# A change to a kernel

A Trainium2 kernel in raw Bass. Each change is traced through the code before it is run; then its result is given, and at the end why.

## The inputs

From the reference program:

~~~python
kernel_name = 'mk_adaln_ffn_d1_seqx_r8_8c658a'
~~~

The reference program's inputs, by name, type and shape:

~~~text
x: float32 [8, 128, 512]
condB_coeff: float32 [8]
mask_Bx4096x4096_ik1: int32 [8, 512, 512]
L0_cond_W: float32 [512, 512]
L0_cond_b: float32 [512]
L0_ffn_gate_w: float32 [16, 512]
L0_ffn_bias: float32 [16]
L0_ffn_Wg: float32 [16, 256, 512]
L0_ffn_Wu: float32 [16, 256, 512]
L0_ffn_Wd: float32 [16, 512, 256]
L0_ffn_Sg: float32 [256, 512]
L0_ffn_Su: float32 [256, 512]
L0_ffn_Sd: float32 [512, 256]
~~~

## The kernel

This version passes the check below. Parts that the changes do not touch are left out, as marked.

~~~python
from contextlib import ExitStack
import concourse.bass as bass
from concourse import mybir
F32 = mybir.dt.float32
F32R = mybir.dt.float32r
BF16 = mybir.dt.bfloat16
I32 = mybir.dt.int32
U32 = mybir.dt.uint32
ALU = mybir.AluOpType
ACT = mybir.ActivationFunctionType
AX_X = mybir.AxisListType.X
P = 128
LOG_P = 7
# ... lines 14 to 19 stand in the diff
        "ident": P, "before": P, "ones": P, "column": P, "slot": n_slots, "power": n_slots,
        "expert": E, "upto": E * E, "below": E * E, "run": E + 2, "token1": 1, "trash": 1,
    }
def adaln_ffn(nc, xT, x, coeff, mask, WT, bias_cond, gateT, bias_gate, WguT, WdT, SguT, SdT, consts, out):
    n_tiles = xT.shape[0]
    H = x.shape[2]
    KH = H // P
    E = gateT.shape[2]
    KI = WdT.shape[2]
    I = KI * P
    NT = n_tiles * P
# ... lines 31 to 33 left out
    NS = 2 * WORD_BITS
    assert MAX_SLOTS <= NS
    SH = n_tiles
    with ExitStack() as ctx:
        def sb(name, shape, dt=F32):
            return ctx.enter_context(nc.sbuf_tensor(name, shape, dt))
        def bank(name):
            return ctx.enter_context(nc.psum_tensor(name, [P, 512], F32))
        def sem(name):
            return ctx.enter_context(nc.semaphore(name))
        h_rows = nc.dram_tensor("h_rows", [NT, ROW], F32, kind="Internal").ap()
        sums = nc.dram_tensor("sums", [NT + P, H], F32, kind="Internal").ap()
        raw_gu = [sb(f"raw_gu{i}", [P, KH, 2 * I]) for i in range(2)]
        raw_d = [sb(f"raw_d{i}", [P, KI, H]) for i in range(2)]
        gu_hi = sb("gu_hi", [P, 2, KH, 2 * I], F32R)
        gu_lo = sb("gu_lo", [P, 2, KH, 2 * I], F32R)
        d_hi = sb("d_hi", [P, 2, KI, H], F32R)
        d_lo = sb("d_lo", [P, 2, KI, H], F32R)
        raw_mask = sb("raw_mask", [P, 2, KH * H], I32)
        sign = [sb(f"sign{i}", [P, KH, H], F32R) for i in range(2)]
        raw_xT = [sb(f"raw_xT{i}", [P, KH, P]) for i in range(2)]
        xT_hi = [sb(f"xT_hi{i}", [P, KH, P], F32R) for i in range(2)]
        xT_lo = [sb(f"xT_lo{i}", [P, KH, P], F32R) for i in range(2)]
        h_nat = [sb(f"h_nat{i}", [P, H]) for i in range(2)]
        hT_hi = sb("hT_hi", [P, n_tiles, KH, P], F32R)
        hT_lo = sb("hT_lo", [P, n_tiles, KH, P], F32R)
        b_cond = sb("b_cond", [P, H])
        c_col = sb("c_col", [P, n_tiles])
# ... lines 62 to 68 left out
        k_all = sb("k_all", [P, sum(layout.values())])
        const, at = {}, 0
# ... lines 71 to 75 left out
        column_b = sb("column_b", [P, P], BF16)
        slot_b = sb("slot_b", [P, NS, E], BF16)
        raw_gate = sb("raw_gate", [P, KH, E])
        gate_hi = sb("gate_hi", [P, KH, E], F32R)
        gate_lo = sb("gate_lo", [P, KH, E], F32R)
        b_gate = sb("b_gate", [P, E])
# ... lines 82 to 97 stand in the diff
        nt_f = sb("nt_f", [P, E])
        end_f = sb("end_f", [P, E])
        base_f = sb("base_f", [P, E])
        active = sb("active", [P, E])
        active_e = sb("active_e", [P, E])
        rank = sb("rank", [P, E])
# ... lines 104 to 114 left out
        hot_e = sb("hot_e", [P, NS, E], BF16)
        AV = sb("AV", [P, n_tiles, 2, NS, E], BF16)
        found = sb("found", [P, NS])
        pad = sb("pad", [P, NS])
        take_i = sb("take_i", [P, NS], U32)
        give_i = sb("give_i", [P, NS], U32)
# ... lines 121 to 156 stand in the diff
        s_xnat = [sem(f"xnat{i}") for i in range(2)]
        s_yst = [sem(f"yst{i}") for i in range(2)]
# ... lines 159 to 166 stand in the diff
            def step(s):
                if s + 1 < MIN_SLOTS:
                    inner(s)
                    step(s + 1)
                elif s + 1 == MAX_SLOTS:
                    last(s)
# ... lines 173 to 184 left out
        class Next:
# ... lines 186 to 195 left out
            def branch(self, s, split, keep):
                is_next, odd, _ = self.at[s]
                with self.eng.If(is_next > 0):
                    with self.eng.If(odd > 0):
                        split(0)
                    with self.eng.Else():
                        split(1)
                with self.eng.Else():
                    keep()
            def split(self, s, done, counted, n, split):
                def keep():
# ... lines 207 to 213 stand in the diff
            def tile_in(t):
                if t >= 2:
                    sp.wait_ge(s_xhi, t - 1)
                    sp.wait_ge(s_xlo, t - 1)
                    sp.wait_ge(s_sign, t - 1)
# ... lines 219 to 239 stand in the diff
                    .then_inc(done[i], 16)
            def run_in(e1, i):
# ... lines 242 to 249 stand in the diff
                sp.wait_ge(s_guhi, 2 * (s + 1))
                sp.wait_ge(s_gulo, 2 * (s + 1))
                load(e1, i, raw_gu, WguT, s_rawgu)
                sp.wait_ge(s_dhi, s + 1)
                sp.wait_ge(s_dlo, s + 1)
                load(e1, i, raw_d, WdT, s_rawd)
            def slot(s):
# ... lines 257 to 266 left out
            sp.wait_ge(s_done, 1)
            sp.dma_start(out.rearrange("t p h -> (t p) h"), sums[0:NT, :]).then_inc(s_out, 16)
            sp.wait_ge(s_out, 16)
        def gather(pool, s):
            if s >= AHEAD:
                pool.wait_ge(s_xgT, s - AHEAD + 1)
                pool.wait_ge(s_cwsel, s - AHEAD + 1)
            pool.indirect_dma_start(xg[s % AHEAD][:], None, h_rows, bass.IndirectOffsetOnAxis(ap=take_i[:, s:s + 1], axis=0))\
# ... lines 275 to 296 stand in the diff
            pool.wait_ge(s_xhi, n_tiles)
# ... lines 298 to 315 stand in the diff
            def scatter(s):
                pool.wait_ge(s_yex, s + 1)
                if s:
                    pool.wait_ge(s_scat, 16 * s)
                pool.indirect_dma_start(sums, bass.IndirectOffsetOnAxis(ap=give_i[:, s:s + 1], axis=0), y[s % 2][:], None,
                                        compute_op=ALU.add).then_inc(s_scat, 16)
# ... lines 322 to 324 left out
            def halves(eng, i, s):
                eng.wait_ge(s_dhi, s + 1)
                eng.tensor_tensor(d_lo[:, i], raw_d[i][:], d_hi[:, i], ALU.subtract).then_inc(s_dlo, 1)
# ... lines 328 to 335 left out
            def last(s):
# ... lines 337 to 340 left out
                if s + 1 < MAX_SLOTS:
                    pool.wait_ge(s_gath[(s + 1) % AHEAD], 16 * ((s + 1) // AHEAD + 1))
                pool.wait_ge(s_scat, 16 * (s + 1))
                pool.sem_inc(s_done, 1)
# ... lines 345 to 374 stand in the diff
                    act.wait_ge(s_zT, m - 1)
                act.activation(silu[m % 2][:], ps_a[m % 2][:, 0:I], ACT.Silu).then_inc(s_silu, 1)
            def zT_hi_of(m):
                act.wait_ge(s_zT, m + 1)
                if m >= 2:
                    act.wait_ge(s_down, m - 1)
                act.copy(zT_hi[m % 2][:], ps_z[:, 0:I]).then_inc(s_zhi, 1)
            for m in range(SH):
# ... lines 383 to 389 stand in the diff
                    act.wait_ge(s_rawd[0], 16)
                    act.copy(d_hi[:, 0], raw_d[0][:]).then_inc(s_dhi, 1)
            def row_hi(s):
                act.wait_ge(s_xgT, s + 1)
                act.wait_ge(s_up, SH + s - 1)
                act.copy(xT_hi[s % 2][:], ps_t[s % 2][:]).then_inc(s_xghi, 1)
            def weighted(s):
                act.wait_ge(s_down, SH + s + 1)
                act.wait_ge(s_cwsel, s + 1)
                if s < 2:
                    act.wait_ge(s_yst[s % 2], 16 * (SH // 2))
                else:
                    act.wait_ge(s_scat, 16 * (s - 1))
# ... lines 403 to 405 left out
            def d_high(s):
                def split(i):
                    act.wait_ge(s_rawd[i], after.loads(s - 1))
                    act.wait_ge(s_down, SH + s - 1)
                    act.copy(d_hi[:, i], raw_d[i][:]).then_inc(s_dhi, 1)
                after.split(s - 1, s_dhi, s, 1, split)
            def high(s):
# ... lines 413 to 416 left out
                def split(i):
                    act.wait_ge(s_rawgu[i], after.loads(s))
                    act.wait_ge(s_up, SH + s)
                    act.copy(gu_hi[:, i, PIECES[0]], raw_gu[i][:, PIECES[0]]).then_inc(s_guhi, 1)
                    others()
                    act.copy(gu_hi[:, i, PIECES[1]], raw_gu[i][:, PIECES[1]]).then_inc(s_guhi, 1)
                    row_hi(s + 1)
# ... lines 424 to 435 left out
            def last(s):
# ... lines 437 to 446 left out
        def _(dve):
            step = [0]
            def link(ins):
                step[0] += 1
                ins.then_inc(s_dve, 1)
            def linked():
                dve.wait_ge(s_dve, step[0])
# ... lines 454 to 515 stand in the diff
            def zT_lo_of(m):
                dve.wait_ge(s_zhi, m + 1)
                if m >= 2:
                    dve.wait_ge(s_down, m - 1)
                dve.tensor_tensor(zT_lo[m % 2][:], ps_z[:, 0:I], zT_hi[m % 2][:], ALU.subtract).then_inc(s_zlo, 1)
            def shared_out(m):
                dve.wait_ge(s_down, m + 1)
                dve.wait_ge(s_xnat[m % 2], 16 * (m // 2 + 1))
                dve.wait_ge(s_hst[m % 2], 16 * (n_tiles // 2))
# ... lines 525 to 554 stand in the diff
                                       const["run"].unsqueeze(2).broadcast_to(by_r), ALU.is_equal))
                link(dve.scalar_tensor_tensor(last_run[:], active[:, E - 1:E], -1.0, rank[:, E - 1:E], ALU.add, ALU.add))
                linked()
                link(dve.tensor_tensor(at_run, at_run, active_e[:].unsqueeze(1).broadcast_to(by_r), ALU.mult))
                link(dve.memset(first[:, 0:1], 1.0))
                link(dve.tensor_tensor(first[:, 1:NS], run_f[:, 1:NS], run_f[:, 0:NS - 1], ALU.not_equal))
                link(dve.tensor_copy(run_i[:], run_f[0:1, :]))
                linked()
                link(dve.tensor_reduce(runs_f[:], at_run, AX_X, ALU.add))
                link(dve.tensor_scalar(run_odd[:], run_i[:], 1, None, ALU.bitwise_and))
# ... lines 565 to 570 stand in the diff
                linked()
                chain(dve.tensor_tensor(flags[0:1], flags[0:1], const["power"][0:1].unsqueeze(1).broadcast_to([1, 2, NS]), ALU.mult))
# ... lines 573 to 631 stand in the diff
                    dve.wait_ge(s_cwsel, s)
                dve.tensor_tensor_reduce(cw_row[:], xg[s % AHEAD][:, H:ROW], hot_e[:, s, :], 1.0, 0.0, ALU.mult, ALU.add,
                                         cw_col[:, s:s + 1]).then_inc(s_cwsel, 1)
# ... lines 635 to 640 stand in the diff
                def piece(i, n):
                    dve.wait_ge(s_guhi, 2 * (s + 1) + n + 1)
                    p = PIECES[n]
                    dve.tensor_tensor(gu_lo[:, i, p], raw_gu[i][:, p], gu_hi[:, i, p], ALU.subtract).then_inc(s_gulo, 1)
                def split(i):
                    dve.wait_ge(s_up, SH + s)
                    piece(i, 0)
                    zT_lo_of(SH + s - 1)
                    piece(i, 1)
                    row_lo(s + 1)
                def keep():
                    dve.wait_ge(s_gulo, 2 * (s + 1))
                    dve.sem_inc(s_gulo, 2)
# ... lines 654 to 662 left out
            def last(s):
# ... lines 664 to 669 left out
        def _(pe):
            def product(dst, pairs, which=None):
                n = len(pairs)
                for i in which or range(n):
                    lhs, rhs = pairs[i]
                    last = pe.matmul(dst, lhs, rhs, start=(i == 0), stop=(i == n - 1))
                return last
            def three(lhi, llo, rhi, rlo, chunks):
                return [(lhs[:, k], rhs(k)) for lhs, rhs in ((lhi, rhi), (lhi, rlo), (llo, rhi)) for k in range(chunks)]
            def fixed(w, *at):
# ... lines 680 to 692 stand in the diff
                pe.wait_ge(s_h, 2 * (t + 1))
                pe.wait_ge(s_small, 16 * N_SMALL)
                if t >= 2:
                    pe.wait_ge(s_hTlo, t - 1)
                for k in range(KH):
                    last = pe.transpose(ps_t[t % 2][:, k * P:(k + 1) * P], h_nat[t % 2][:, k * P:(k + 1) * P], const["ident"])
                last.then_inc(s_hT, 1)
            def gate(t):
# ... lines 701 to 707 stand in the diff
                    cond(t)
                if 1 <= t <= n_tiles:
                    turn(t - 1)
                if t >= 2:
                    gate(t - 2)
            UP = 3 * KH
            THIRDS = [range(0, UP // 3), range(UP // 3, 2 * UP // 3), range(2 * UP // 3, UP)]
# ... lines 715 to 719 left out
            def up(m, pairs, part):
                if part == 0 and m >= 2:
                    pe.wait_ge(s_zmul, m - 1)
                last = product(ps_a[m % 2][:], pairs, THIRDS[part])
                if part == 2:
# ... lines 725 to 730 stand in the diff
                    last = pe.transpose(ps_z[:, k * P:(k + 1) * P], silu[m % 2][:, k * P:(k + 1) * P], const["ident"])
                last.then_inc(s_zT, 1)
            def down(m, dh, dl):
                s = m - SH
                pe.wait_ge(s_zhi, m + 1)
                if s >= 0:
                    pe.wait_ge(s_dhi, s + 1)
                if 2 <= m < SH + 2:
                    pe.wait_ge(s_ysh, m - 1)
                elif m >= SH + 2:
                    pe.wait_ge(s_yex, m - SH - 1)
                pairs = three(zT_hi[m % 2], zT_lo[m % 2], dh, dl, KI)
                product(ps_b[m % 2][:], pairs, range(0, KI))
                if s >= 0:
                    pe.wait_ge(s_dlo, s + 1)
                product(ps_b[m % 2][:], pairs, range(KI, 2 * KI))
# ... lines 747 to 755 stand in the diff
                    pe.matmul(ps_g[:, (t + 1) * E:n_tiles * E], ones_r[:], sel[:, t:t + 1, :].broadcast_to([P, n, E]),
                              start=(t == 0), stop=False, skip_group_check=True)
                pe.matmul(ps_g[:, 0:n_tiles * E], before_r[:], flat, start=False, stop=True, skip_group_check=True)
                pe.matmul(ps_g[:, n_tiles * E:n_tiles * E + E], ones_r[:], sel_all[:], start=True, stop=True,
# ... lines 760 to 765 stand in the diff
                last.then_inc(s_list, 1)
            def turn_rows(s):
                pe.wait_ge(s_gath[s % AHEAD], 16 * (s // AHEAD + 1))
                if s >= 2:
                    pe.wait_ge(s_xglo, s - 1)
                for k in range(KH):
                    last = pe.transpose(ps_t[s % 2][:, k * P:(k + 1) * P], xg[s % AHEAD][:, k * P:(k + 1) * P], const["ident"])
# ... lines 773 to 785 stand in the diff
                if m == SH - 1:
                    turn_rows(0)
# ... lines 788 to 795 stand in the diff
            odd_words = flag_words(pe, 1)
            def run_weights(s):
                odd = flag(odd_words, s)
                g = pe.snap(odd * (KH * 2 * I), min_val=0, max_val=KH * 2 * I)
                d = pe.snap(odd * (KI * H), min_val=0, max_val=KI * H)
# ... lines 801 to 805 left out
            def begin(s):
                gu_w, d_of[s] = run_weights(s)
                m = SH + s
                pairs = up_pairs(m, *gu_w)
                pe.wait_ge(s_guhi, 2 * (s + 1))
# ... lines 811 to 824 left out
            def last(s):
# ... lines 826 to 874 left out
~~~

## The check

Each version is built for the chip and then run in the instruction-level simulator with its race detector on. The run must end, and the outputs must be finite and agree with the reference within bounds. A version can fail by a data race, a semaphore race, a deadlock, NaN or inf, wrong values, a read of memory that it has not written, or a refusal by the build. The simulator fills memory that was never written with NaN and refuses most reads of bytes that still belong to an earlier tile. The race detector takes semaphore waits and drains, with what follows from them, as order. Queue order serves between TensorE's matmuls and transposes, except in the row-tile case below; on another engine it does not order a compute instruction's write after an earlier compute instruction's read, whatever the distance. It also counts as data races, when nothing orders them, two engines on one PSUM bank and 32-partition quadrant, reads included; two matmuls from different row tiles of one tiling mode into one bank and quadrant; and two Pool instructions in which different Q7 cores both read or both write the same 16 partitions, the cores being counted from each operand's start partition. A wait on an engine's compute instruction covers its earlier compute instructions. Most reads of SBUF or PSUM bytes last written under another tensor's name are refused, padding included.

## Change 1, to the kernel above

~~~diff
--- before.py
+++ after.py
@@ -14,6 +14,7 @@
 TOPK = 4
 WORD_BITS = 24
 AHEAD = 3
+PAIR = 2
 MARK = 64
 def const_layout(E, n_slots):
     return {
@@ -82,16 +83,16 @@
         scores = sb("scores", [P, n_tiles, E])
         top8 = sb("top8", [P, n_tiles, 8])
         idx8 = sb("idx8", [P, n_tiles, 8], U32)
-        idxf = sb("idxf", [P, n_tiles, 8])
+        idxf = sb("idxf", [P, PAIR, 8])
+        hot = sb("hot", [P, PAIR, E, TOPK])
         wsum = sb("wsum", [P, n_tiles])
         winv = sb("winv", [P, n_tiles])
-        wk = sb("wk", [P, n_tiles, TOPK])
         cw = sb("cw", [P, n_tiles, E])
         sel = sb("sel", [P, n_tiles, E], F32R)
         sel_all = sb("sel_all", [P, E], F32R)
         pos_i = sb("pos_i", [P, n_tiles * E], I32)
         sl_i = sb("sl_i", [P, n_tiles * E], I32)
-        col_f = sb("col_f", [P, n_tiles, E])
+        col_b = sb("col_b", [P, n_tiles, E], BF16)
         sl_f = sb("sl_f", [P, n_tiles, E])
         sl_b = sb("sl_b", [P, n_tiles, E], BF16)
         nt_i = sb("nt_i", [P, E], I32)
@@ -121,36 +122,37 @@
         cw_row = sb("cw_row", [P, E])
         cw_col = sb("cw_col", [P, MAX_SLOTS])
         scratch = raw_mask[:].rearrange("p a b -> p (a b)")
-        B = [scratch[:, i * NT // 2:(i + 1) * NT // 2].bitcast(BF16).rearrange("p (t c) -> p t c", t=n_tiles)
-             for i in range(2)]
         def part(start, *shape):
             n = 1
             for d in shape:
                 n *= d
             v = scratch[:, start:start + n].bitcast(F32)
-            if len(shape) == 2:
-                return v.rearrange("p (a b) -> p a b", a=shape[0])
-            return v.rearrange("p (a b c) -> p a b c", a=shape[0], b=shape[1])
-        hot = part(0, n_tiles, E, TOPK)
-        hotw = part(n_tiles * E * TOPK, n_tiles, E, TOPK)
+            return v.rearrange("p (a b) -> p a b", a=shape[0])
         ended = part(0, NS, E)
         ended_a = part(NS * E, NS, E)
         begun = part(2 * NS * E, NS, E)
         tri = part(3 * NS * E, E, E)
         at_run = part(3 * NS * E, E + 2, E)
+        at = 3 * NS * E + (E + 2) * E
+        B = [scratch[:, at + i * NT // 2:at + (i + 1) * NT // 2].bitcast(BF16).rearrange("p (t c) -> p t c", t=n_tiles)
+             for i in range(2)]
         ps_a = [bank(f"ps_a{i}") for i in range(2)]
         ps_b = [bank(f"ps_b{i}") for i in range(2)]
         ps_t = [bank(f"ps_t{i}") for i in range(2)]
         ps_z = bank("ps_z")
         ps_g = bank("ps_g")
-        (s_small, s_wst0, s_wst1, s_whi, s_wlo, s_xhi, s_xlo, s_sign, s_cond, s_h, s_hT, s_hThi, s_hTlo,
+        ps_gate = [ps_g, ps_z]
+        PIECES = [slice(0, KH // 2), slice(KH // 2, KH)]
+        (s_small, s_wst, s_whi, s_wlo, s_xhi, s_xlo, s_sign, s_cond, s_h, s_hT, s_hThi, s_hTlo,
          s_gate, s_gwhi, s_gwlo, s_sig, s_cw, s_cwst, s_sel, s_pos, s_words, s_dve, s_B, s_list, s_idx,
          s_up, s_silu, s_zmul, s_zT, s_zhi, s_zlo, s_down, s_ysh, s_yex, s_trash,
-         s_guhi, s_gulo, s_dhi, s_dlo, s_xgT, s_xghi, s_xglo, s_cwsel, s_scat, s_done, s_out, s_const) = [
+         s_guhi, s_gulo, s_dhi, s_dlo, s_xgT, s_xghi, s_xglo, s_cwsel, s_scat, s_done, s_out, s_bias, s_eq, s_av,
+         s_ranked, s_hot) = [
             sem(n) for n in (
-                "small wst0 wst1 whi wlo xhi xlo sign cond h hT hThi hTlo gate gwhi gwlo sig cw cwst sel pos "
+                "small wst whi wlo xhi xlo sign cond h hT hThi hTlo gate gwhi gwlo sig cw cwst sel pos "
                 "words dve B list idx up silu zmul zT zhi zlo down ysh yex trash guhi gulo dhi dlo xgT xghi xglo "
-                "cwsel scat done out const").split()]
+                "cwsel scat done out bias eq av ranked hot").split()]
+        s_w = [sem(f"w{i}") for i in range(len(PIECES))]
         s_xT = [sem(f"xT{i}") for i in range(2)]
         s_hst = [sem(f"hst{i}") for i in range(2)]
         s_mask = [sem(f"mask{i}") for i in range(2)]
@@ -159,8 +161,10 @@
         s_rawgu = [sem(f"rawgu{i}") for i in range(2)]
         s_rawd = [sem(f"rawd{i}") for i in range(2)]
         s_gath = [sem(f"gath{i}") for i in range(AHEAD)]
-        N_SMALL = 5
-        lists_after = {m: range(4 * (m - 1), 4 * m) for m in range(1, 5)}
+        N_SMALL = 3
+        N_SPLIT = 5
+        SPLIT_AT = SH - 2
+        lists_after = {3: range(0, 3), 4: range(3, 7), 5: range(7, 12), 6: range(12, E)}
         def slots(eng, inner, last):
             eng.wait_ge(s_words, 1)
             count = eng.value_load(words[0:1, 0:1], min_val=MIN_SLOTS, max_val=MAX_SLOTS)
@@ -207,7 +211,6 @@
                     self.eng.wait_ge(done, counted)
                     self.eng.sem_inc(done, n)
                 self.branch(s, split, keep)
-        PIECES = [slice(0, KH // 2), slice(KH // 2, KH)]
         block = ctx.enter_context(nc.Block())
         @block.sync
         def _(sp):
@@ -219,21 +222,23 @@
                 sp.dma_start(raw_xT[t % 2][:], xT[t]).then_inc(s_xT[t % 2], 16)
                 sp.dma_start(raw_mask[:, t % 2, :], mask[t].rearrange("p k n -> p (k n)")).then_inc(s_mask[t % 2], 16)
             sp.dma_start(raw_xT[0][:], xT[0]).then_inc(s_xT[0], 16)
-            sp.dma_start(raw_gu[0][:], WT).then_inc(s_wst0, 16)
+            for p, done in zip(PIECES, s_w):
+                sp.dma_start(raw_gu[0][:, p], WT[:, p]).then_inc(done, 16)
             sp.dma_start(raw_mask[:, 0, :], mask[0].rearrange("p k n -> p (k n)")).then_inc(s_mask[0], 16)
-            for dst, src in ((b_cond[:], bias_cond), (c_col[:], coeff), (raw_gate[:], gateT), (b_gate[:], bias_gate),
-                             (k_all[:], consts)):
+            sp.dma_start(b_cond[:], bias_cond).then_inc(s_bias, 16)
+            sp.dma_start(c_col[:], coeff).then_inc(s_bias, 16)
+            tile_in(1)
+            for dst, src in ((raw_gate[:], gateT), (b_gate[:], bias_gate), (k_all[:], consts)):
                 sp.dma_start(dst, src).then_inc(s_small, 16)
-            tile_in(1)
             for t in range(n_tiles):
                 if t + 2 < n_tiles:
                     tile_in(t + 2)
                 if t == 3:
-                    sp.dma_start(raw_gu[1][:], SguT).then_inc(s_wst1, 16)
-                    sp.dma_start(raw_d[1][:], SdT).then_inc(s_wst1, 16)
+                    sp.dma_start(raw_gu[1][:], SguT).then_inc(s_wst, 16)
+                    sp.dma_start(raw_d[1][:], SdT).then_inc(s_wst, 16)
                 sp.wait_ge(s_h, 2 * (t + 1))
                 sp.dma_start(h_rows[t * P:(t + 1) * P, 0:H], h_nat[t % 2][:]).then_inc(s_hst[t % 2], 16)
-            sp.wait_ge(s_cw, 1)
+            sp.wait_ge(s_cw, n_tiles)
             sp.dma_start(h_rows.rearrange("(t p) c -> p t c", p=P)[:, :, H:ROW], cw[:]).then_inc(s_cwst, 16)
             def load(e1, i, raw, weights, done):
                 sp.dma_start(raw[i][:], weights[bass.ds(e1 - 1, 1), :, :, :].rearrange("e p k n -> (e p) k n"))\
@@ -242,8 +247,8 @@
                 load(e1, i, raw_gu, WguT, s_rawgu)
                 load(e1, i, raw_d, WdT, s_rawd)
             sp.wait_ge(s_words, 1)
-            sp.wait_ge(s_whi, 2)
-            sp.wait_ge(s_wlo, 2)
+            sp.wait_ge(s_whi, N_SPLIT)
+            sp.wait_ge(s_wlo, N_SPLIT)
             for r in range(2):
                 run_in(sp.value_load(runs_i[0:1, r:r + 1], min_val=1, max_val=E), r)
             def next_but_one(s, i, e1):
@@ -275,22 +280,12 @@
                 .then_inc(s_gath[s % AHEAD], 16)
         @block.gpsimd
         def _(pool):
-            def split_lo(s):
-                pool.wait_ge((s_wst0, s_wst1)[s], 16 * (1 + s))
-                pool.wait_ge(s_whi, s + 1)
-                last = pool.tensor_tensor(gu_lo[:, s], raw_gu[s][:], gu_hi[:, s], ALU.subtract)
-                if s:
-                    last = pool.tensor_tensor(d_lo[:, s], raw_d[s][:], d_hi[:, s], ALU.subtract)
-                last.then_inc(s_wlo, 1)
-            split_lo(0)
             for t in range(n_tiles):
                 pool.wait_ge(s_mask[t % 2], 16 * (t // 2 + 1))
                 if t >= 2:
                     pool.wait_ge(s_cond, t - 1)
                 pool.tensor_scalar(sign[t % 2][:], raw_mask[:, t % 2, :], 2, -1, ALU.mult, ALU.add).then_inc(s_sign, 1)
-                if t == 5:
-                    split_lo(1)
-            pool.wait_ge(s_small, 16 * N_SMALL)
+            pool.wait_ge(s_bias, 32)
             pool.dma_start(sums[NT:NT + P, :], b_cond[:]).then_inc(s_trash, 16)
             def residual_in(m):
                 pool.dma_start(x_nat[m % 2], x[m]).then_inc(s_xnat[m % 2], 16)
@@ -298,18 +293,25 @@
             pool.wait_ge(s_xlo, n_tiles)
             residual_in(0)
             residual_in(1)
+            def experts_of_slots():
+                pool.wait_ge(s_ranked, 2)
+                pool.tensor_tensor(hot_e[:], begun, ended, ALU.subtract).then_inc(s_hot, 1)
             for m in range(SH):
                 pool.wait_ge(s_ysh, m + 1)
                 pool.dma_start(sums[m * P:(m + 1) * P, :], y[m % 2][:]).then_inc(s_yst[m % 2], 16)
                 if m + 2 < SH:
                     residual_in(m + 2)
-                if m == SH - 3:
-                    pool.wait_ge(s_idx, 1)
+                if m == 3:
+                    experts_of_slots()
+                if m == SH - 2:
+                    pool.wait_ge(s_idx, 2)
                     for q in s_hst:
                         pool.wait_ge(q, 16 * (n_tiles // 2))
                     pool.wait_ge(s_cwst, 16)
                     for s in range(AHEAD):
                         gather(pool, s)
+                    pool.wait_ge(s_dhi, 1)
+                    pool.tensor_tensor(d_lo[:, 0], raw_d[0][:], d_hi[:, 0], ALU.subtract).then_inc(s_dlo, 1)
             pool.wait_ge(s_trash, 16)
             for i in range(2):
                 pool.wait_ge(s_yst[i], 16 * (SH // 2))
@@ -345,30 +347,38 @@
             slots(pool, inner, last)
         @block.scalar
         def _(act):
-            def split_hi(s):
-                act.wait_ge((s_wst0, s_wst1)[s], 16 * (1 + s))
-                last = act.copy(gu_hi[:, s], raw_gu[s][:])
-                if s:
-                    last = act.copy(d_hi[:, s], raw_d[s][:])
-                last.then_inc(s_whi, 1)
+            def high_of(dst, src):
+                act.copy(dst, src).then_inc(s_whi, 1)
             def x_hi(t):
+                if t >= n_tiles:
+                    return
                 act.wait_ge(s_xT[t % 2], 16 * (t // 2 + 1))
                 if t >= 2:
                     act.wait_ge(s_cond, t - 1)
                 act.copy(xT_hi[t % 2][:], raw_xT[t % 2][:]).then_inc(s_xhi, 1)
             x_hi(0)
-            split_hi(0)
+            for p, done in zip(PIECES, s_w):
+                act.wait_ge(done, 16)
+                high_of(gu_hi[:, 0, p], raw_gu[0][:, p])
+            x_hi(1)
             act.wait_ge(s_small, 16 * N_SMALL)
             act.copy(gate_hi[:], raw_gate[:]).then_inc(s_gwhi, 1)
-            for t in range(n_tiles):
-                if t + 1 < n_tiles:
-                    x_hi(t + 1)
-                act.wait_ge(s_hT, t + 1)
-                act.copy(hT_hi[:, t], ps_t[t % 2][:]).then_inc(s_hThi, 1)
+            for t in range(n_tiles + 1):
+                x_hi(t + 2)
+                if t:
+                    act.wait_ge(s_hT, t)
+                    act.copy(hT_hi[:, t - 1], ps_t[(t - 1) % 2][:]).then_inc(s_hThi, 1)
+                if t == 3:
+                    act.wait_ge(s_wst, 32)
+                    for p in PIECES:
+                        high_of(gu_hi[:, 1, p], raw_gu[1][:, p])
                 if t == 4:
-                    split_hi(1)
-            act.wait_ge(s_gate, n_tiles)
-            act.activation(scores[:], ps_g[:, 0:n_tiles * E], ACT.Sigmoid).then_inc(s_sig, 1)
+                    high_of(d_hi[:, 1], raw_d[1][:])
+                if t >= PAIR + 1 and t % PAIR or t == n_tiles:
+                    j = (t - PAIR) // PAIR
+                    act.wait_ge(s_gate, PAIR * (j + 1))
+                    at = slice(PAIR * j, PAIR * (j + 1))
+                    act.activation(scores[:, at], ps_gate[j % 2][:, at.start * E:at.stop * E], ACT.Sigmoid).then_inc(s_sig, 1)
             def silu_of(m):
                 act.wait_ge(s_up, m + 1)
                 if m >= 2:
@@ -383,7 +393,11 @@
                 silu_of(m)
                 if m:
                     zT_hi_of(m - 1)
-                if m == 5:
+                if m == 1:
+                    for t in range(n_tiles):
+                        act.wait_ge(s_eq, t + 1)
+                        act.activation(AV[:, t, 0], AV[:, t, 1], ACT.Copy, scale=const["token1"]).then_inc(s_av, 1)
+                if m == SPLIT_AT:
                     act.wait_ge(s_rawgu[0], 16)
                     for p in PIECES:
                         act.copy(gu_hi[:, 0, p], raw_gu[0][:, p]).then_inc(s_guhi, 1)
@@ -454,62 +468,78 @@
             def chain(ins):
                 link(ins)
                 linked()
-            dve.wait_ge(s_xT[0], 16)
             def x_lo(t):
+                if t >= n_tiles:
+                    return
                 dve.wait_ge(s_xhi, t + 1)
                 if t >= 2:
                     dve.wait_ge(s_cond, t - 1)
                 dve.tensor_tensor(xT_lo[t % 2][:], raw_xT[t % 2][:], xT_hi[t % 2][:], ALU.subtract).then_inc(s_xlo, 1)
+            split = [0]
+            def low_of(dst, src, high):
+                split[0] += 1
+                dve.wait_ge(s_whi, split[0])
+                dve.tensor_tensor(dst, src, high, ALU.subtract).then_inc(s_wlo, 1)
+            def route(j):
+                tiles = range(PAIR * j, PAIR * (j + 1))
+                at = slice(tiles.start, tiles.stop)
+                dve.wait_ge(s_sig, j + 1)
+                chain(dve.tensor_tensor(scores[:, at], scores[:, at], b_gate[:].unsqueeze(1).broadcast_to([P, PAIR, E]), ALU.add))
+                for t in tiles:
+                    link(dve.max(top8[:, t, :], scores[:, t, :]))
+                linked()
+                for t in tiles:
+                    link(dve.max_index(idx8[:, t, :], top8[:, t, :], scores[:, t, :]))
+                link(dve.tensor_reduce(wsum[:, at], top8[:, at, 0:TOPK], AX_X, ALU.add))
+                linked()
+                link(dve.tensor_copy(idxf[:], idx8[:, at]))
+                chain(dve.tensor_scalar(winv[:, at], wsum[:, at], 1e-20, None, ALU.add))
+                for n in range(PAIR):
+                    link(dve.tensor_tensor(hot[:, n], idxf[:, n, 0:TOPK].unsqueeze(1).broadcast_to([P, E, TOPK]),
+                                           const["expert"].unsqueeze(2).broadcast_to([P, E, TOPK]), ALU.is_equal))
+                link(dve.reciprocal(wsum[:, at], winv[:, at]))
+                linked()
+                with nc.allow_low_precision(reason="0 and 1"):
+                    dve.tensor_reduce(sel[:, at], hot[:], AX_X, ALU.add).then_inc(s_sel, 1)
+                dve.wait_ge(s_sel, j + 1)
+                for t in tiles:
+                    dve.scalar_tensor_tensor(cw[:, t], sel[:, t].bitcast(F32), wsum[:, t:t + 1], scores[:, t],
+                                             ALU.mult, ALU.mult).then_inc(s_cw, 1)
             x_lo(0)
+            for p in PIECES:
+                low_of(gu_lo[:, 0, p], raw_gu[0][:, p], gu_hi[:, 0, p])
+            x_lo(1)
             dve.wait_ge(s_gwhi, 1)
             dve.tensor_tensor(gate_lo[:], raw_gate[:], gate_hi[:], ALU.subtract).then_inc(s_gwlo, 1)
             link(dve.tensor_copy(before_r[:], const["before"]))
             link(dve.tensor_copy(ones_r[:], const["ones"]))
             link(dve.tensor_copy(column_b[:], const["column"]))
             link(dve.tensor_scalar(slot_b[:], const["slot"].unsqueeze(2).broadcast_to([P, NS, E]), float(MARK), None, ALU.add))
-            for t in range(n_tiles):
-                if t + 1 < n_tiles:
-                    x_lo(t + 1)
-                dve.wait_ge(s_cond, t + 1)
-                dve.wait_ge(s_small, 16 * N_SMALL)
-                if t >= 2:
-                    dve.wait_ge(s_hT, t - 1)
-                    dve.wait_ge(s_hst[t % 2], 16 * (t // 2))
-                dve.scalar_tensor_tensor(h_nat[t % 2][:], ps_b[t % 2][:], c_col[:, t:t + 1], b_cond[:],
-                                         ALU.mult, ALU.add).then_inc(s_h, 1)
-                dve.wait_ge(s_h, 2 * t + 1)
-                dve.tensor_tensor(h_nat[t % 2][:], h_nat[t % 2][:], ps_a[t % 2][:], ALU.add).then_inc(s_h, 1)
-                dve.wait_ge(s_hThi, t + 1)
-                dve.tensor_tensor(hT_lo[:, t], ps_t[t % 2][:], hT_hi[:, t], ALU.subtract).then_inc(s_hTlo, 1)
-            dve.wait_ge(s_sig, 1)
-            dve.wait_ge(s_sign, n_tiles)
-            chain(dve.tensor_tensor(scores[:], scores[:], b_gate[:].unsqueeze(1).broadcast_to([P, n_tiles, E]), ALU.add))
-            for t in range(n_tiles):
-                link(dve.max(top8[:, t, :], scores[:, t, :]))
-            linked()
-            for t in range(n_tiles):
-                link(dve.max_index(idx8[:, t, :], top8[:, t, :], scores[:, t, :]))
-            link(dve.tensor_reduce(wsum[:], top8[:, :, 0:TOPK], AX_X, ALU.add))
-            linked()
-            link(dve.tensor_copy(idxf[:], idx8[:]))
-            chain(dve.tensor_scalar(winv[:], wsum[:], 1e-20, None, ALU.add))
-            for t in range(n_tiles):
-                link(dve.tensor_tensor(hot[:, t], idxf[:, t, 0:TOPK].unsqueeze(1).broadcast_to([P, E, TOPK]),
-                                       const["expert"].unsqueeze(2).broadcast_to([P, E, TOPK]), ALU.is_equal))
-            link(dve.reciprocal(wsum[:], winv[:]))
-            linked()
-            with nc.allow_low_precision(reason="0 and 1"):
-                dve.tensor_reduce(sel[:], hot, AX_X, ALU.add).then_inc(s_sel, 1)
-            link(dve.tensor_tensor(wk[:], top8[:, :, 0:TOPK], wsum[:].unsqueeze(2).broadcast_to([P, n_tiles, TOPK]), ALU.mult))
-            dve.wait_ge(s_sel, 1)
+            dve.wait_ge(s_bias, 32)
+            for t in range(n_tiles + 1):
+                if t < n_tiles:
+                    dve.wait_ge(s_cond, t + 1)
+                    if t >= 2:
+                        dve.wait_ge(s_hT, t - 1)
+                        dve.wait_ge(s_hst[t % 2], 16 * (t // 2))
+                    dve.scalar_tensor_tensor(h_nat[t % 2][:], ps_b[t % 2][:], c_col[:, t:t + 1], b_cond[:],
+                                             ALU.mult, ALU.add).then_inc(s_h, 1)
+                    dve.wait_ge(s_h, 2 * t + 1)
+                    dve.tensor_tensor(h_nat[t % 2][:], h_nat[t % 2][:], ps_a[t % 2][:], ALU.add).then_inc(s_h, 1)
+                x_lo(t + 2)
+                if t:
+                    dve.wait_ge(s_hThi, t)
+                    dve.tensor_tensor(hT_lo[:, t - 1], ps_t[(t - 1) % 2][:], hT_hi[:, t - 1], ALU.subtract).then_inc(s_hTlo, 1)
+                if t == 3:
+                    for p in PIECES:
+                        low_of(gu_lo[:, 1, p], raw_gu[1][:, p], gu_hi[:, 1, p])
+                if t == 4:
+                    low_of(d_lo[:, 1], raw_d[1][:], d_hi[:, 1])
+                if t >= PAIR + 1 and t % PAIR or t == n_tiles:
+                    route((t - PAIR) // PAIR)
             with nc.allow_low_precision(reason="counts up to the number of tiles"):
                 dve.tensor_reduce(sel_all[:], sel[:].bitcast(F32).rearrange("p t e -> p e t"), AX_X, ALU.add).then_inc(s_sel, 1)
-            linked()
-            for t in range(n_tiles):
-                link(dve.tensor_tensor(hotw[:, t], hot[:, t], wk[:, t].unsqueeze(1).broadcast_to([P, E, TOPK]), ALU.mult))
-            linked()
-            dve.tensor_reduce(cw[:], hotw, AX_X, ALU.add).then_inc(s_cw, 1)
-            dve.wait_ge(s_cw, 1)
+            dve.wait_ge(s_sign, n_tiles)
             def zmul(m):
                 dve.wait_ge(s_silu, m + 1)
                 dve.tensor_tensor(silu[m % 2][:], silu[m % 2][:], ps_a[m % 2][:, I:2 * I], ALU.mult).then_inc(s_zmul, 1)
@@ -525,30 +555,37 @@
                 if m >= 2:
                     dve.wait_ge(s_yst[m % 2], 16 * (m // 2))
                 dve.tensor_tensor(y[m % 2][:], x_nat[m % 2], ps_b[m % 2][:], ALU.add).then_inc(s_ysh, 1)
-            def tables():
+            def counts():
                 dve.wait_ge(s_pos, 1)
-                pos, counts = ps_g[:, 0:n_tiles * E], ps_g[:, n_tiles * E:n_tiles * E + E]
+                pos, many = ps_g[:, 0:n_tiles * E], ps_g[:, n_tiles * E:n_tiles * E + E]
                 link(dve.tensor_copy(pos_i[:], pos))
-                chain(dve.tensor_scalar(nt_i[:], counts, float(P - 1), None, ALU.add))
+                chain(dve.tensor_scalar(nt_i[:], many, float(P - 1), None, ALU.add))
+                link(dve.tensor_scalar(sl_i[:], pos_i[:], LOG_P, None, ALU.arith_shift_right))
                 chain(dve.tensor_scalar(nt_i[:], nt_i[:], LOG_P, None, ALU.arith_shift_right))
+                link(dve.tensor_scalar(pos_i[:], pos_i[:], P - 1, None, ALU.bitwise_and))
                 chain(dve.tensor_copy(nt_f[:], nt_i[:]))
-                by_e = [P, E, E]
-                upto = const["upto"].rearrange("p (a b) -> p a b", a=E)
-                below = const["below"].rearrange("p (a b) -> p a b", a=E)
+                link(dve.tensor_copy(sl_f[:], sl_i[:]))
+                link(dve.tensor_copy(col_b[:], pos_i[:]))
                 chain(dve.tensor_tensor(tri, nt_f[:].unsqueeze(1).broadcast_to(by_e), upto, ALU.mult))
                 link(dve.tensor_scalar(active[:], nt_f[:], 1.0, None, ALU.min))
                 chain(dve.tensor_reduce(end_f[:], tri, AX_X, ALU.add))
-                link(dve.tensor_tensor(base_f[:], end_f[:], nt_f[:], ALU.subtract))
+                chain(dve.tensor_tensor(base_f[:], end_f[:], nt_f[:], ALU.subtract))
+                chain(dve.tensor_tensor(sl_f[:], sl_f[:], base_f[:].unsqueeze(1).broadcast_to([P, n_tiles, E]), ALU.add))
+                chain(dve.scalar_tensor_tensor(sl_b[:], sel[:].bitcast(F32), float(MARK), sl_f[:], ALU.mult, ALU.add))
+            by_e, by_s, by_r = [P, E, E], [P, NS, E], [P, E + 2, E]
+            upto = const["upto"].rearrange("p (a b) -> p a b", a=E)
+            below = const["below"].rearrange("p (a b) -> p a b", a=E)
+            def rank_runs():
                 chain(dve.tensor_tensor(tri, active[:].unsqueeze(1).broadcast_to(by_e), below, ALU.mult))
-                by_s = [P, NS, E]
-                slot_of = const["slot"].unsqueeze(2).broadcast_to(by_s)
-                link(dve.tensor_tensor(ended, slot_of, end_f[:].unsqueeze(1).broadcast_to(by_s), ALU.is_ge))
-                chain(dve.tensor_reduce(rank[:], tri, AX_X, ALU.add))
+                for at_slot, bound in ((ended, end_f), (begun, base_f)):
+                    dve.tensor_tensor(at_slot, const["slot"].unsqueeze(2).broadcast_to(by_s),
+                                      bound[:].unsqueeze(1).broadcast_to(by_s), ALU.is_ge).then_inc(s_ranked, 1)
+                dve.wait_ge(s_ranked, 1)
+                link(dve.tensor_reduce(rank[:], tri, AX_X, ALU.add))
                 link(dve.tensor_tensor(ended_a, ended, active[:].unsqueeze(1).broadcast_to(by_s), ALU.mult))
                 link(dve.tensor_tensor(active_e[:], active[:], const["expert"], ALU.mult))
-                link(dve.tensor_tensor(begun, slot_of, base_f[:].unsqueeze(1).broadcast_to(by_s), ALU.is_ge))
                 linked()
-                by_r = [P, E + 2, E]
+            def name_runs():
                 link(dve.tensor_tensor(active_e[:], active_e[:], active[:], ALU.add))
                 link(dve.tensor_reduce(run_f[:], ended_a, AX_X, ALU.add))
                 link(dve.tensor_tensor(at_run, rank[:].unsqueeze(1).broadcast_to(by_r),
@@ -565,6 +602,7 @@
                 link(dve.tensor_copy(first_i[:], first[0:1, :]))
                 link(dve.tensor_scalar(flags[:, 0, :], run_f[:], last_run[:, 0:1], None, ALU.is_lt))
                 linked()
+            def pack_words():
                 link(dve.tensor_copy(runs_i[:], runs_f[0:1, :]))
                 link(dve.tensor_tensor(flags[:, 0, :], flags[:, 0, :], first[:], ALU.mult))
                 link(dve.tensor_copy(flags[0:1, 1, :], run_odd[:]))
@@ -573,59 +611,62 @@
                 link(dve.tensor_copy(words_f[0:1, 0:1], end_f[0:1, E - 1:E]))
                 chain(dve.tensor_reduce(words_f[0:1, 1:5], flags[0:1].rearrange("p k (w b) -> p (k w) b", w=2), AX_X, ALU.add))
                 dve.tensor_copy(words[0:1, 0:5], words_f[0:1, 0:5]).then_inc(s_words, 1)
-            def places():
-                link(dve.tensor_tensor(hot_e[:], begun, ended, ALU.subtract))
-                chain(dve.tensor_scalar(sl_i[:], pos_i[:], LOG_P, None, ALU.arith_shift_right))
-                link(dve.tensor_copy(sl_f[:], sl_i[:]))
-                chain(dve.tensor_scalar(pos_i[:], pos_i[:], P - 1, None, ALU.bitwise_and))
-                link(dve.tensor_copy(col_f[:], pos_i[:]))
-                chain(dve.tensor_tensor(sl_f[:], sl_f[:], base_f[:].unsqueeze(1).broadcast_to([P, n_tiles, E]), ALU.add))
-                chain(dve.scalar_tensor_tensor(sl_b[:], sel[:].bitcast(F32), float(MARK), sl_f[:], ALU.mult, ALU.add))
+            def chosen():
                 for t in range(n_tiles):
-                    link(dve.tensor_tensor(AV[:, t, 1], sl_b[:, t].unsqueeze(1).broadcast_to([P, NS, E]), slot_b[:], ALU.is_equal))
-                linked()
+                    dve.tensor_tensor(AV[:, t, 1], sl_b[:, t].unsqueeze(1).broadcast_to(by_s), slot_b[:], ALU.is_equal)\
+                        .then_inc(s_eq, 1)
+            def tile_numbers():
                 for t in range(n_tiles):
-                    link(dve.tensor_scalar(AV[:, t, 0], AV[:, t, 1], const["token1"], None, ALU.mult))
-                linked()
-                for t in range(n_tiles):
-                    link(dve.tensor_scalar(AV[:, t, 1], AV[:, t, 1], float(t), None, ALU.mult))
-                linked()
-            def columns(e):
-                if e >= 2:
-                    dve.wait_ge(s_list, e - 1)
-                for t in range(n_tiles):
-                    last = dve.tensor_scalar(B[e % 2][:, t, :], column_b[:], col_f[:, t, e:e + 1], None, ALU.is_equal)
-                last.then_inc(s_B, 1)
+                    dve.wait_ge(s_av, t + 1)
+                    dve.wait_ge(s_eq, t + 1)
+                    last = dve.tensor_scalar(AV[:, t, 1], AV[:, t, 1], float(t), None, ALU.mult)
+                    last.then_inc(s_eq, 1)
+            def columns(*experts):
+                for e in experts:
+                    if e >= 2:
+                        dve.wait_ge(s_list, e - 1)
+                    by_c = [P, n_tiles, P]
+                    dve.tensor_tensor(B[e % 2], column_b[:].unsqueeze(1).broadcast_to(by_c),
+                                      col_b[:, :, e:e + 1].broadcast_to(by_c), ALU.is_equal).then_inc(s_B, 1)
             def indices():
                 dve.wait_ge(s_list, E)
                 chain(dve.tensor_copy(pad[:], ps_g[:, 0:NS]))
                 chain(dve.scalar_tensor_tensor(found[:], ps_g[:, NS:2 * NS], float(P), pad[:], ALU.mult, ALU.add))
                 link(dve.tensor_scalar(pad[:], found[:], 0.0, const["trash"], ALU.is_equal, ALU.mult))
                 chain(dve.tensor_scalar(found[:], found[:], -1.0, None, ALU.add))
-                link(dve.tensor_scalar(take_i[:], found[:], 0.0, None, ALU.max))
-                link(dve.tensor_tensor(give_i[:], found[:], pad[:], ALU.add))
-                linked()
-                dve.memset(cw_row[:, 0:1], 0.0).then_inc(s_idx, 1)
+                dve.tensor_scalar(take_i[:], found[:], 0.0, None, ALU.max).then_inc(s_idx, 1)
+                dve.tensor_tensor(give_i[:], found[:], pad[:], ALU.add).then_inc(s_idx, 1)
             for m in range(SH):
                 zmul(m)
                 if m:
                     zT_lo_of(m - 1)
-                    shared_out(m - 1)
+                if m >= 2:
+                    shared_out(m - 2)
                 if m == 0:
-                    tables()
+                    counts()
                 if m == 1:
-                    places()
-                if m in lists_after:
-                    for e in lists_after[m]:
-                        columns(e)
+                    chosen()
+                if m == 2:
+                    columns(0, 1)
+                    tile_numbers()
+                if m == 3:
+                    columns(2)
+                    rank_runs()
+                    columns(3)
                 if m == 4:
+                    columns(4)
+                    name_runs()
+                    columns(5, 6)
+                    pack_words()
+                if m == 5:
+                    columns(*range(7, 12))
+                if m == 6:
+                    columns(*range(12, E))
                     indices()
-                if m == 5:
+                if m == SPLIT_AT:
                     for n, p in enumerate(PIECES):
                         dve.wait_ge(s_guhi, n + 1)
                         dve.tensor_tensor(gu_lo[:, 0, p], raw_gu[0][:, p], gu_hi[:, 0, p], ALU.subtract).then_inc(s_gulo, 1)
-                    dve.wait_ge(s_dhi, 1)
-                    dve.tensor_tensor(d_lo[:, 0], raw_d[0][:], d_hi[:, 0], ALU.subtract).then_inc(s_dlo, 1)
             def row_lo(s):
                 dve.wait_ge(s_gath[s % AHEAD], 16 * (s // AHEAD + 1))
                 if s:
@@ -635,6 +676,8 @@
                 dve.wait_ge(s_xghi, s + 1)
                 dve.wait_ge(s_up, SH + s - 1)
                 dve.tensor_tensor(xT_lo[s % 2][:], ps_t[s % 2][:], xT_hi[s % 2][:], ALU.subtract).then_inc(s_xglo, 1)
+            shared_out(SH - 2)
+            dve.wait_ge(s_hot, 1)
             row_lo(0)
             after = Next(dve)
             def low(s):
@@ -680,13 +723,19 @@
                 return lambda k: w[(slice(None),) + at + (k,)]
             def cond(t):
                 pe.wait_ge(s_xhi, t + 1)
-                pe.wait_ge(s_xlo, t + 1)
-                pe.wait_ge(s_whi, 1)
-                pe.wait_ge(s_wlo, 1)
                 if t >= 2:
                     pe.wait_ge(s_h, 2 * (t - 1))
                 i = t % 2
-                product(ps_a[i][:], three(xT_hi[i], xT_lo[i], fixed(gu_hi, 0), fixed(gu_lo, 0), KH))
+                pairs = three(xT_hi[i], xT_lo[i], fixed(gu_hi, 0), fixed(gu_lo, 0), KH)
+                half = KH // 2
+                for n in range(2):
+                    pe.wait_ge(s_whi, n + 1)
+                    product(ps_a[i][:], pairs, range(n * half, (n + 1) * half))
+                for n in range(2):
+                    pe.wait_ge(s_wlo, n + 1)
+                    product(ps_a[i][:], pairs, range(KH + n * half, KH + (n + 1) * half))
+                pe.wait_ge(s_xlo, t + 1)
+                product(ps_a[i][:], pairs, range(2 * KH, 3 * KH))
                 pe.wait_ge(s_sign, t + 1)
                 product(ps_b[i][:], [(h[i][:, k], sign[i][:, k]) for h in (xT_hi, xT_lo) for k in range(KH)]).then_inc(s_cond, 1)
             def turn(t):
@@ -701,7 +750,10 @@
                 pe.wait_ge(s_hThi, t + 1)
                 pe.wait_ge(s_hTlo, t + 1)
                 pe.wait_ge(s_gwlo, 1)
-                product(ps_g[:, t * E:(t + 1) * E], three(hT_hi[:, t], hT_lo[:, t], fixed(gate_hi), fixed(gate_lo), KH))\
+                j = t // PAIR
+                if j >= 2:
+                    pe.wait_ge(s_sig, j - 1)
+                product(ps_gate[j % 2][:, t * E:(t + 1) * E], three(hT_hi[:, t], hT_lo[:, t], fixed(gate_hi), fixed(gate_lo), KH))\
                     .then_inc(s_gate, 1)
             for t in range(n_tiles + 2):
                 if t < n_tiles:
@@ -725,6 +777,8 @@
                     last.then_inc(s_up, 1)
             def turn_z(m):
                 pe.wait_ge(s_zmul, m + 1)
+                if m == 0:
+                    pe.wait_ge(s_sig, n_tiles // PAIR)
                 if m:
                     pe.wait_ge(s_zlo, m)
                 for k in range(KI):
@@ -747,9 +801,8 @@
                 pe.wait_ge(s_zlo, m + 1)
                 product(ps_b[m % 2][:], pairs, range(2 * KI, 3 * KI)).then_inc(s_down, 1)
             def positions():
-                pe.wait_ge(s_sel, 2)
-                pe.wait_ge(s_sig, 1)
-                pe.wait_ge(s_dve, 2)
+                pe.wait_ge(s_sel, n_tiles // PAIR + 1)
+                pe.wait_ge(s_sig, n_tiles // PAIR)
                 flat = sel[:].rearrange("p t e -> p (t e)")
                 for t in range(n_tiles - 1):
                     n = n_tiles - 1 - t
@@ -760,6 +813,7 @@
                           skip_group_check=True).then_inc(s_pos, 1)
             def make_list(e):
                 pe.wait_ge(s_B, e + 1)
+                pe.wait_ge(s_eq, 2 * n_tiles)
                 for t in range(n_tiles):
                     last = pe.matmul(ps_g[:, 0:2 * NS], B[e % 2][:, t, :], AV[:, t, :, :, e],
                                      start=(e == 0 and t == 0), stop=(e == E - 1 and t == n_tiles - 1))
@@ -773,13 +827,15 @@
                 last.then_inc(s_xgT, 1)
             pe.wait_ge(s_h, 2 * n_tiles)
             pe.wait_ge(s_hTlo, n_tiles)
-            pe.wait_ge(s_whi, 2)
-            pe.wait_ge(s_wlo, 2)
+            pe.wait_ge(s_whi, N_SPLIT)
+            pe.wait_ge(s_wlo, N_SPLIT)
             sh_gu = (fixed(gu_hi, 1), fixed(gu_lo, 1))
             sh_d = (fixed(d_hi, 1), fixed(d_lo, 1))
             for m in range(SH):
                 pairs = up_pairs(m, *sh_gu)
                 up(m, pairs, 0)
+                if m == 1:
+                    positions()
                 if m:
                     turn_z(m - 1)
                 up(m, pairs, 1)
@@ -788,8 +844,6 @@
                 up(m, pairs, 2)
                 if m:
                     down(m - 1, *sh_d)
-                if m == 0:
-                    positions()
                 for e in lists_after.get(m, ()):
                     make_list(e)
             pe.wait_ge(s_words, 1)
~~~

### Trace

**Step 1. Hunks in order.**
- Constants: `PAIR = 2`.
- Buffers: `idxf` shrinks, `hot` gets its own tensor, `wk` goes, `col_f` becomes bf16 `col_b`.
- Scratch in `raw_mask`: `hot`/`hotw` go, and both `B` move behind `at_run`.
- Names: `ps_gate = [ps_g, ps_z]`, and `PIECES` moves up. Semaphores `bias eq av ranked hot` and `s_w` are new. `N_SMALL = 3`, `N_SPLIT = 5`, `SPLIT_AT = SH - 2`, new `lists_after`.
- SP: WT in two pieces, `s_bias`, `s_wst`, and `s_cw` awaited at `n_tiles`.
- Pool: the weight subtractions go, `experts_of_slots` comes at m == 3, gathers move from `SH - 3` to `SH - 2`, and `d_lo[:, 0]` is added.
- ACT: pairwise sigmoid, AV products at m == 1, split at `SPLIT_AT`.
- DVE: `route(j)` per pair, tables cut into parts, `shared_out(m - 2)`, and a trailing `shared_out(SH - 2)`.
- PE: piecewise `cond`, two gate banks, positions at m == 1, new waits.

**Step 2. Sizes.** The old code splits at m == 5 and gathers at `SH - 3`, and the lists cover 16 experts, so SH = n_tiles = 8 and E = 16 are taken. `WORD_BITS = 24` gives NS = 48. The `ps_t` width gives KH = 4. Does the moved `B` fit? `at` = 3·768 + 18·16 = 2592 words, plus 2·512 gives 3616, below the 2·2048 = 4096 words of `raw_mask`. It overlaps neither `tri` nor `at_run`. The mask bytes are dead by `dve.wait_ge(s_sign, n_tiles)`. The semaphore tuple and the name string both count 51.

**Step 3. Conditioning pipeline.** Can `x_hi(t + 2)` starve something? At t = 0, `x_hi(2)` waits `s_cond` 1. `cond(0)` needs `s_whi` 2, `s_wlo` 2, `s_xlo` 1 and `s_sign` 1, all issued earlier on their queues. At t = 3, `x_hi(5)` waits `s_cond` 4. `cond(3)` needs `s_h` 4 and `s_xlo` 4, which DVE gave at trip 1. SP's `tile_in(5)` follows `s_h` 6, from DVE trip 2. At t = 7 `x_hi(9)` returns at once. The pipeline advances.

**Step 4. Gate banks.** ACT's condition fires at t = 3, 5, 7, 8 with j = 0, 1, 2, 3. Trip 3 waits `s_gate` 2, and `gate(1)` on PE trip 3 needs `s_hTlo` 2, given by DVE trip 2. `gate(4)` reuses `ps_g` after `s_sig` 1, and `gate(6)` reuses `ps_z` after `s_sig` 2. Each `start` clears bits and not data, as the Trainium skill's PSUM page says, and each tile's group is finished before the next opens. So the earlier tile's columns survive. `turn_z(0)` writes `ps_z` only after `pe.wait_ge(s_sig, n_tiles // PAIR)`. No bank conflict is seen.

**Step 5. Routing.** Are `idxf` and `hot` safe to reuse? The previous pair's reads end before `dve.wait_ge(s_sel, j + 1)`. `wsum` is rewritten by `reciprocal` after the chained read, and `linked()` covers the result. `s_sel` counts 4 + 1 = 5, which is what `positions` awaits. Dropping `s_dve` 2 is harmless, because DVE wrote `before_r` and `ones_r` earlier and a wait covers earlier instructions. `s_cw` reaches 8 for SP.

**Step 6. AV and lists.** ACT waits `s_eq` t + 1 up to 8. `chosen` supplies 8, and `tile_numbers` goes on only behind `s_av`. `make_list` waits `s_eq` 16. At m = 3, `columns(2)` waits `s_list` 1 from PE's `make_list(0)`, whose `s_B` 1 came at m = 2. At m = 6, `columns(15)` waits `s_list` 14 while PE is in its lists for m = 6, after `down(5)`, which needs `s_ysh` 4 and `s_zlo` 6. Both are met by then. `indices` gets `s_list` 16.

**Step 7. Experts on Pool.** At m = 3 Pool waits `s_ysh` 4, which `shared_out(3)` gives at DVE m = 5, then `s_ranked` 2 from DVE m = 3. Both operands sit in SBUF. Nothing fails here.

**Step 8. The deferred shared output against the gathers.** Does the first gather still start in time? PE's trip m = 7 runs `up(7, pairs, 0)`, `turn_z(6)`, `up(7, pairs, 1)`, then the unchanged `if m == SH - 1: turn_rows(0)`, and only then `up(7, pairs, 2)`. `turn_rows(0)` begins with `pe.wait_ge(s_gath[s % AHEAD], 16 * (s // AHEAD + 1))`, so `s_gath[0]` must be 16.

The first increment of `s_gath[0]` is `gather(pool, 0)`, now under `if m == SH - 2:`. Pool's trip 6 opens with `pool.wait_ge(s_ysh, m + 1)`, so it needs `s_ysh` 7, and trip 5 before it needs 6.

DVE now gives these increments:
- Trip 2: `shared_out(0)`, `s_ysh` 1.
- Trip 4: `shared_out(2)`, `s_ysh` 3.
- Trip 6: `shared_out(4)`, `s_ysh` 5.
- Trip 7: `zmul(7)` comes first, then `zT_lo_of(6)`, then `shared_out(5)` for 6.
- After the loop: `shared_out(6)` for 7.

`zmul(7)` waits `dve.wait_ge(s_silu, m + 1)` = 8. ACT's `silu_of(7)` waits `act.wait_ge(s_up, m + 1)` = 8. PE raises `s_up` only at `part == 2`, so its eighth increment is in `up(7, pairs, 2)`, queued behind `turn_rows(0)`.

**Step 9. The cycle tested for an exit.** PE waits for the gather. Pool waits at trip 5 for `s_ysh` 6. DVE waits in `zmul(7)` for `s_silu` 8. ACT waits for `s_up` 8. PE holds that increment behind its own wait.

Could another place issue the first gather? The `AHEAD` loop in Pool's SH loop is the only one before the slots code, which Pool reaches after this loop. Could `s_ysh` rise elsewhere? It rises only in `shared_out`, on DVE.

In the code before, `shared_out(5)` ran at DVE trip 6 and the gather needed `s_ysh` 6, so PE's trip 7 was served. Both moves in the diff push the wrong way: one delays the value by a trip, the other asks for one more. The cycle uses only SH-relative indices and does not rest on SH = 8.

**Step 10. Remaining places.** Pool's `d_lo[:, 0]` waits `s_dhi` 1 from ACT's trip 6. `s_idx` 2 is met by DVE's trip 6. The final `dve.wait_ge(s_hot, 1)` would be met. Some slot code is left out, but it lies after the block.

**Step 11. Weighing.** No race, illegal operand or missing writer was found before this point. The four-engine wait cycle in the last shared tile holds on every schedule, so the forecast is that the run stops with PE in `turn_rows(0)`.

Verdict before the run: it deadlocks (chance of passing: 3 in 100).

### Result

The version deadlocked.

~~~text
DeadlockException: Deadlock detected!
simulate(): machine quiescent with 22 timeline(s) still parked — deadlock:
  Core 0: DVE waits for ACT, ACT waits for PE, PE waits for PL, PL waits for DVE.
  The program has branches, so an instruction said to be still to come may never run.
  Core 0: DVE is stuck at I-13545 (TensorTensor, kernel.py:545): silu (Sem126) is 7 and must be >= 8. ACT I-6912 (Activation, kernel.py:386) would add 1, but comes 1 
~~~

## Trying a fix

Steps 8 and 9 found it: DVE is in `zmul(7)`, `silu` 7 of 8, and ACT's increment waits on PE, Pool, DVE; the message is cut there. Before `zmul(7)`, `s_ysh` reaches 5, so gathers belong in Pool's trip `SH - 4`; `SH - 3` still needs 6.

~~~diff
--- before.py
+++ after.py
@@ -304,5 +304,5 @@
                 if m == 3:
                     experts_of_slots()
-                if m == SH - 2:
+                if m == SH - 4:
                     pool.wait_ge(s_idx, 2)
                     for q in s_hst:
~~~

Pool's trip 4 needs `s_ysh` 5, given by `shared_out(4)` in DVE's trip 6, which also gives `s_idx` 2. Waiting for `s_dhi` 1 there needs only ACT's trip 6. The store of tile 4 and `residual_in(6)` precede the gathers, so `shared_out(5)` and `shared_out(6)` are served. Stores 5 to 7 follow later. The main risk is a second fault in the slot code, partly left out, which the deadlock hid. Chance of passing: 84 in 100.

The patched version passed the check.

The run confirms that gathers in trip `SH - 4` end the deadlock (not run on a chip). The patch cures the fault but gives up the later gathers; Pool's store 5 and `residual_in(7)` now wait behind `s_idx` 2 and `s_dhi` 1. In the forecast, "needs only ACT's trip 6" omits SP's load behind `act.wait_ge(s_rawd[0], 16)`. With the gathers left in trip `SH - 2`, deferring PE's `turn_rows(0)` past `down(6)`, which follows `up(7, pairs, 2)`, is another cure, not run; ahead of `down(6)` it would still deadlock, because `shared_out(6)` waits for `s_down` 7.

## Why change 1 failed

The rule comes from the code: no engine passes its own unmet wait, so a wait must not stand ahead of an increment on which its producer depends. Before the change, the count that the gather needed was given ahead of DVE's `zmul(7)`.

Either move closes the cycle alone (not run): the old gather place needs a count that is now deferred, and the new place needs one more, which even `shared_out(m - 1)` gives only after that `zmul`. A chip would hang too, since the Trainium skill's page on debugging hangs names unsatisfiable semaphore waits as a cause.

The trace in hindsight. The forecast was right. Steps 8 and 9 decided it, and both hold. The message prints a semaphore value for DVE alone, so Pool's stop at `s_ysh` 6 rests on the code.

Step 2 inferred SH = 8 from the old constants; the silu wait of 8 agrees. Step 10 left unread the slot code that is left out; the cycle does not need it, and the pass shows no second fault hidden behind the deadlock. The lists and expert hand-off of steps 6 and 7 stand unchanged in the patched version.

To carry over. When a change defers an increment or the issue of a DMA, follow the waits through every engine, in the last loop trip as in the others: check that no engine waits for what was moved ahead of its own increment on which the moved work depends.
